# A change to a kernel

A Trainium2 kernel in raw Bass. Each change is traced through the code before it is run; then its result is given, and at the end why.

## The inputs

From the reference program:

~~~python
kernel_name = 'mk_lm_tower_d1_tok_ids2048_r4_0e961c'
~~~

The reference program's inputs, by name, type and shape:

~~~text
x: int32 [2, 1024]
L0_tok_emb_table: float32 [128, 512]
L0_tok_norm_weight: float32 [512]
L0_tok_proj_weight: float32 [512, 512]
L0_attn_wq: float32 [512, 512]
L0_attn_wk: float32 [512, 128]
L0_attn_wv: float32 [512, 128]
L0_attn_wo: float32 [512, 512]
L0_ffn_w_gate: float32 [2048, 512]
L0_ffn_w_up: float32 [2048, 512]
L0_ffn_w_down: float32 [512, 2048]
~~~

## The kernel

This version passes the check below. Parts that the changes do not touch are left out, as marked.

~~~python
import concourse.bass as bass
from concourse import mybir
from contextlib import ExitStack
ALU = mybir.AluOpType
ACT = mybir.ActivationFunctionType
AX = mybir.AxisListType
F32 = mybir.dt.float32
# ... lines 8 to 14 stand in the diff
HID = 2048
TOK = B * SEQ
DC = D // P
HC = HID // P
TILES = TOK // P
BLK = 256
TPB = BLK // P
BLOCKS = TOK // BLK
# ... lines 23 to 28 left out
CH = 1024
NCH = 24
SHIFT = 3 * CH
# ... lines 32 to 35 left out
POOL_HALVES = tuple(i for i in range(FIRST_HALVES, NCH) if i % 2 == 0)
EPS_RMS, EPS_LN = 1e-6, 1e-5
# ... lines 38 to 43 stand in the diff
YT_SLOT = (12, 20)
FIRST_SLOTS = dict(wo=(19, 21), ln=(21, 21), xhat=(21, 21), xn=(22, 23), fetch=(21, 22), m=(23, 3))
# ... lines 46 to 54 stand in the diff
    ctx = ExitStack()
    with ctx:
# ... lines 57 to 60 left out
        wbuf = sb("ffn_weights", 2 * NCH * CH + SHIFT, F16)
        gated = sb("gated_split", 2 * HC * BLK, F16)
        gth, gtl = (gated[:, i * HC * BLK:(i + 1) * HC * BLK].rearrange("p (j n) -> p j n", j=HC) for i in (0, 1))
        Wo = sb("wo_split", 2 * DC * D, F16)
# ... lines 65 to 80 left out
        ident = sb("ident", P, F32)
# ... lines 82 to 87 left out
        ag, g2, th = ([agth[:, (2 * i + j) * BLK:(2 * i + j + 1) * BLK] for j in (0, 1)] for i in (0, 1, 2))
# ... lines 89 to 91 left out
        sc = sb("scales", 64, F32)
        pm = sb("part_max", 64, F32)
        idx = sb("indices", 3 * TILES, I32)
        idx_x, idx_l, idx_g = (idx[:, i * TILES:(i + 1) * TILES] for i in range(3))
# ... lines 96 to 103 left out
        def dn_w(j, h):
            return half(16 + j // 2, h)[:, (j % 2) * D:(j % 2 + 1) * D]
        outs = [wbuf[:, NCH * 2 * CH + i * 1024:NCH * 2 * CH + (i + 1) * 1024].bitcast(F32) for i in range(2)]
        g32 = gated[:, :].bitcast(F32)
        t_proj = g32[:, 0:2048].rearrange("p (k n) -> p k n", k=DC)
        t_projc = g32[:, 2048:4096].rearrange("p (k n) -> p k n", k=DC)
        L0 = g32[:, 0:4096]
        a32 = act[:, :].bitcast(F32)
        t_w = a32[:, 0:3072].rearrange("p (k n) -> p k n", k=DC)
# ... lines 113 to 118 stand in the diff
        t_row = WT[:, 0:3072]
        t_q = WT[:, 0:2048]
# ... lines 121 to 132 left out
        t_junk = raw_pair(9).bitcast(F16)
        t_sq = raw_pair(8).bitcast(F16)
        t_diag32 = agth[:, 0:P]
# ... lines 136 to 145 left out
        t_xl = q0f[:, 1250:1266]
        t_xg = q0f[:, 1266:1282]
        t_ri = q0f[:, 1282:1298].bitcast(I32)
        t_rhi = q0f[:, 1298:1314].bitcast(I32)
        t_rlo = q0f[:, 1314:1330].bitcast(I32)
# ... lines 151 to 153 left out
        ps = ctx.enter_context(nc.psum_tensor("banks", [P, 8 * 512], F32))
        bank = [ps[:, i * 512:(i + 1) * 512] for i in range(8)]
        bank16 = [b.bitcast(F16) for b in bank]
        f_bank = bank[0:3]
        b_Q, b_S, b_PV, b_tail = bank16[3], bank[4:6], bank[6], bank[7]
        def tail(t):
            return f_bank[0] if t == 0 else b_tail
        x_in, emb_in, embT_in, nw_in, w_in, wo_in = (sem(n) for n in ("x_in", "emb_in", "embT_in", "nw_in", "wqkv_in", "wo_in"))
        proj_in = [sem(f"proj{i}_in") for i in range(DC)]
        ffn_in = [sem(f"ffn_pair{i}_in") for i in range(12)]
# ... lines 164 to 172 stand in the diff
        rows_in, mL_in, mG_in = ([sem(f"{n}{k}_in") for k in range(TPB)] for n in ("token_rows", "local_max", "group_max"))
        m_rdy, mstep = sem("m_ready"), sem("m_step")
# ... lines 175 to 186 left out
        s_q, s_k, s_v, s_wo, s_g, s_u, s_d = (col(8 + i) for i in range(7))
        r_q, r_k, r_v = (col(16 + i) for i in range(3))
        c_exp, c_vo, c_tanh, c_gu, c_out, c_a = (col(20 + i) for i in range(6))
        POWQ, POWV, POWWO, POWG, POWD = 40, 42, 43, 44, 47
        def pw(i):
            return sc[:, i:i + 1]
        block = ctx.enter_context(nc.Block())
        @block.sync
        def _(sp):
            sp.dma_start(idx_x, x_col).then_inc(x_in, 16)
            sp.dma_start(e_embT.rearrange("p (k u) -> p k u", k=DC), embT).then_inc(embT_in, 16)
            sp.dma_start(t_nw, nw).then_inc(nw_in, 16)
            for k in range(DC):
                sp.dma_start(t_proj[:, k, :], projT[k * P:(k + 1) * P, :]).then_inc(proj_in[k], 16)
            sp.dma_start(e_emb, emb).then_inc(emb_in, 16)
            sp.dma_start(t_w, wqkv).then_inc(w_in, 16)
            def load_pair(i):
                sp.dma_start(raw_pair(i), ffn_w[i]).then_inc(ffn_in[i], 16)
# ... lines 205 to 214 stand in the diff
            for i in range(8):
                load_pair(i)
            write_table(0)
            for k in range(TPB):
                for landed in (rows_in[k], mL_in[k], mG_in[k]):
                    sp.wait_ge(landed, 16)
            sp.wait_ge(tab["gu_sq"], 16)
            load_pair(8)
            load_pair(9)
            sp.wait_ge(tab["seen_mm"], 1)
            load_pair(10)
            sp.wait_ge(tab["wo_lo"], 1)
            load_pair(11)
            write_table(1)
            for t in range(TILES):
                sp.wait_ge(fin_rdy, t + 1)
                sp.dma_start(out[t * P:(t + 1) * P, :], outs[t % 2]).then_inc(stored[t % 2], 16)
            for k in range(TPB):
                sp.wait_ge(stored[k], 16 * BLOCKS)
        @block.gpsimd
        def _(pool):
            g = nc.gpsimd
# ... lines 237 to 242 stand in the diff
            pool.wait_ge(consts, 3)
            g.affine_select(out=t_tri[:, 0:512], in_=t_tri[:, 0:512], compare_op=ALU.is_ge, fill=0.0, base=0,
# ... lines 245 to 247 left out
            g.affine_select(out=ident[:, :], in_=ident[:, :], compare_op=ALU.not_equal, fill=1.0, base=0,
                            pattern=[[-1, P]], channel_multiplier=1).then_inc(consts, 1)
            g.memset(t_q, 0.0).then_inc(tab["zeroed"], 1)
            g.memset(t_kst, 0.0)
            kst = t_kst.rearrange("p (g c) -> p g c", g=KV)
            g.memset(Va3[:, :, 2 * HD:PVW], 1.0).then_inc(tab["zeroed"], 1)
            pool.wait_ge(tab["zeroed"], 2)
            g.memset(kst[:, :, MROW:MROW + 2], ONE_K).then_inc(tab["zeroed"], 1)
            for kk in (KstA[:, :], KstB[:, :], *KbA):
                g.memset(kk, 0.0)
# ... lines 258 to 265 stand in the diff
                    pool.wait_ge(h1_rdy, t - TPB + 1)
# ... lines 267 to 292 stand in the diff
                pool.wait_ge(ffn_in[i // 2], 16)
                if i == 16:
                    pool.wait_ge(tab["dn_scaled"], 1)
# ... lines 296 to 298 left out
            def phase(n, att, ffn, m):
                at = FIRST_SLOTS if n == 0 else LATER_SLOTS
                for s in range(SLOTS):
                    if ffn and 1 <= s <= HC:
# ... lines 303 to 305 left out
                        g.tensor_tensor(gtl[:, j, :], g2[j % 2], gth[:, j, :], ALU.subtract).then_inc(gt_lo, 1)
                    if att and 1 <= s <= UPB:
                        V = n * UPB + s - 1
                        pool.wait_ge(wt_hi, V + 1)
                        g.tensor_tensor(WTl[V % RING], E[V % RING][:, :], WTh[V % RING], ALU.subtract).then_inc(wt_lo, 1)
                    if att and 5 <= s < UPB + 5 and s % 2 == 1:
# ... lines 312 to 319 left out
                        g.tensor_tensor(yv, pv[:, :, 0:HD], pv[:, :, HD:2 * HD], ALU.add).then_inc(num_rdy, 1)
# ... lines 321 to 325 left out
                    for k in range(TPB):
                        t = n * TPB + k
                        if att and s == at["fetch"][k] and t + TPB < TILES:
                            if t + TPB == TILES // B:
                                pool.wait_ge(g_out[1], 16)
                                for i in range(4):
                                    pool.wait_ge(l_out[1][i], 16)
                            fetch_rows(t + TPB)
                            fetch_max(t + TPB)
                    if n == 1:
# ... lines 336 to 344 stand in the diff
            phase(BLOCKS, False, True, BLOCKS - 1)
        @block.scalar
        def _(actq):
            a = nc.scalar
            for k in range(DC):
                actq.wait_ge(proj_in[k], 16)
                a.activation(t_junk[:, 512 * k:512 * (k + 1)], t_proj[:, k, :], ACT.Copy, scale=-1.0 / D,
                             accum_out=t_pmean[:, k:k + 1]).then_inc(tab["pmean"], 1)
            actq.wait_ge(emb_in, 16)
            a.activation(t_junk[:, 2048:2560], e_emb, ACT.Square, accum_out=st[:, 0:1]).then_inc(tab["ssq"], 1)
            for i in range(4):
                actq.wait_ge(tab["counts"], i + 1)
                a.activation(cT[:, i * 512:(i + 1) * 512], bank[i], ACT.Copy, scale=C_UP).then_inc(tab["counts_ev"], 1)
# ... lines 358 to 365 stand in the diff
                actq.wait_ge(ffn_in[i], 16)
                src = raw_pair(i).rearrange("p (c m n) -> p m c n", c=2, m=2)
                for m in range(2):
                    u = 2 * i + m
                    if u >= 2:
                        actq.wait_ge(tab["gu_sq"], u - 1)
# ... lines 372 to 378 stand in the diff
            actq.wait_ge(tab["cols"], 1)
            actq.wait_ge(tab["zeroed"], 4)
            kv3 = bank[6][:, 0:256].rearrange("p (i g d) -> p i g d", i=2, d=HD)
            for c in (0, 2):
                a.activation(kst[:, :, c, :], kv3[:, 0], ACT.Copy, scale=r_k).then_inc(tab["kh"], 1)
            a.activation(Va3[:, :, 0:HD], kv3[:, 1], ACT.Copy, scale=r_v).then_inc(tab["vh"], 1)
            qt = t_q.rearrange("p (h c d) -> p h c d", h=HEADS, d=HD)
            actq.wait_ge(tab["qm"], 1)
            q3 = bank[7].rearrange("p (h d) -> p h d", d=HD)
            for c in (0, 1):
                a.activation(qt[:, :, c, :], q3, ACT.Copy, scale=r_q).then_inc(tab["qh"], 1)
# ... lines 390 to 395 stand in the diff
            a.activation(t_QT[:, 0:1024], bank16[6], ACT.Copy).then_inc(tab["qT_ev"], 1)
            actq.wait_ge(tab["scaled"], 1)
            a.activation(Wo[:, 0:DC * D], t_wo, ACT.Copy, scale=s_wo).then_inc(tab["wo_hi"], 1)
            actq.wait_ge(tab["kn"], 1)
            a.activation(KstA[0:64, :], bank16[5][0:64, :], ACT.Copy).then_inc(tab["kn_ev"], 1)
            actq.wait_ge(tab["kn_ev"], 1)
            a.activation(KstB[64:128, :], bank16[5][64:128, :], ACT.Copy).then_inc(tab["kn_ev"], 1)
            for i in range(2, 5):
                squares(i)
            for i in range(5, 8):
                squares(i)
            def split_high(i):
                actq.wait_ge(ffn_in[i // 2], 16)
                if i == 0:
                    actq.wait_ge(tab["gu_scaled"], 1)
                    for b in range(B):
                        actq.wait_ge(g_out[b], 16)
                if i == 16:
                    actq.wait_ge(tab["dn_scaled"], 1)
                if i >= 2:
                    actq.wait_ge(split_lo, i - 1)
                last = a.activation(half(i, 0)[:, 0:512], raw(i)[:, 0:512], ACT.Copy, scale=s_g if i < 16 else s_d)
# ... lines 418 to 420 left out
            def phase(n, att, ffn, m):
                at = FIRST_SLOTS if n == 0 else LATER_SLOTS
                for s in range(SLOTS):
                    if ffn and 1 <= s <= HC:
                        j = s - 1
                        i = m * HC + j
                        actq.wait_ge(gu_rdy, i + 1)
                        if i > 1:
                            actq.wait_ge(a_rdy, i - 1)
                        a.activation(th[j % 2], f_bank[j % 3][:, 0:BLK], ACT.Tanh, scale=c_tanh).then_inc(th_rdy, 1)
                    if att and s < UPB:
                        V = n * UPB + s
                        actq.wait_ge(scores, V + 1)
                        if V >= RING:
                            actq.wait_ge(wt_lo, V - RING + 1)
                        a.activation(E[V % RING][:, :], b_S[V % 2], ACT.Exp, scale=c_exp).then_inc(exp_done, 1)
                    if ffn and 1 <= s <= HC:
                        j = s - 1
                        actq.wait_ge(g2_rdy, m * HC + j + 1)
                        a.activation(gth[:, j, :], g2[j % 2], ACT.Copy).then_inc(gt_hi, 1)
                    if att and 1 <= s <= UPB:
                        V = n * UPB + s - 1
                        actq.wait_ge(w_rdy, V + 1)
                        if V >= RING:
                            actq.wait_ge(pv_rdy, V - RING + 1)
                        a.activation(WTh[V % RING], E[V % RING][:, :], ACT.Copy).then_inc(wt_hi, 1)
                    if att and 4 <= s < UPB + 4 and s % 2 == 0:
                        i = (s - 4) // 2
                        k, gp = divmod(i, 4)
                        actq.wait_ge(pv_rdy, n * UPB + 2 * i + 2)
                        t = n * TPB + k
                        if gp == 0 and t >= TPB:
                            actq.wait_ge(y_rdy, t - TPB + 1)
                        w = 2 * REP * PVW
                        a.activation(PVs[k][:, gp * w:(gp + 1) * w], b_PV[:, 0:w], ACT.Copy).then_inc(pv_ev, 1)
                    for k in range(TPB):
                        t = n * TPB + k
                        if att and s == YT_SLOT[k]:
                            actq.wait_ge(yt_rdy, t + 1)
                            if t > 0:
                                actq.wait_ge(wo_rdy, t)
                            a.activation(yT[:, 0:D], tail(t), ACT.Copy).then_inc(yt_hi, 1)
                        if att and s == at["xn"][k]:
                            actq.wait_ge(xt_rdy, t + 1)
                            if t == 0:
                                actq.wait_ge(tab["groups"], 2)
                                for i in range(4):
                                    actq.wait_ge(l_out[1][i], 16)
                            if n >= 2:
                                actq.wait_ge(gu_rdy, (n - 1) * HC)
                            a.activation(xTh[n % 2][:, :, k * P:(k + 1) * P], tail(t).rearrange("p (c n) -> p c n", c=DC),
                                         ACT.Copy, scale=X_UP).then_inc(xt_hi, 1)
# ... lines 473 to 483 left out
        def _(dve):
            v = nc.vector
            steps = [0]
            def link(ins):
                steps[0] += 1
                ins.then_inc(vstep, 1)
                dve.wait_ge(vstep, steps[0])
# ... lines 491 to 496 left out
            def rsqrt_pair(half_x, y0, tmp):
                for k in range(2):
                    last = v.tensor_scalar(tmp[k].bitcast(I32), half_x[k].bitcast(I32), 1, None, ALU.logical_shift_right)
                link(last)
                for k in range(2):
                    last = v.tensor_scalar(y0[k].bitcast(I32), tmp[k].bitcast(I32), -1.0, RSQRT_MAGIC, ALU.mult, ALU.add)
                link(last)
                for _ in range(NEWTON):
                    for k in range(2):
                        last = v.scalar_tensor_tensor(tmp[k], y0[k], y0[k], half_x[k], ALU.mult, ALU.mult)
                    link(last)
# ... lines 508 to 521 stand in the diff
                link(v.tensor_scalar(d.bitcast(I32), d.bitcast(I32), 0x7F800000, None, ALU.bitwise_and))
                link(v.reciprocal(sc[:, 60:60 + n], d))
            dve.wait_ge(x_in, 16)
            link(v.tensor_copy(t_xc, idx_x))
            dve.wait_ge(consts, 3)
            v.tensor_tensor(t_on.rearrange("p (t u) -> p t u", t=TILES),
                            t_iota_r.unsqueeze(1).broadcast_to([P, TILES, VOCAB]),
                            t_xc.unsqueeze(2).broadcast_to([P, TILES, VOCAB]), ALU.is_equal).then_inc(tab["onehot"], 1)
            dve.wait_ge(embT_in, 16)
            dve.wait_ge(nw_in, 16)
            v.tensor_tensor(t_eT, t_eT, t_nw.unsqueeze(2).broadcast_to([P, DC, VOCAB]), ALU.mult).then_inc(tab["eT"], 1)
            for k in range(DC):
                dve.wait_ge(tab["pmean"], k + 1)
                v.tensor_scalar(t_projc[:, k, :], t_proj[:, k, :], t_pmean[:, k:k + 1], None, ALU.add).then_inc(tab["projc"], 1)
            link(v.tensor_scalar(t_u256, t_u256, -1.0 / 256.0, None, ALU.mult))
            v.tensor_scalar(t_xg, t_xc, 8.0, None, ALU.mult)
            dve.wait_ge(consts, 6)
            v.tensor_scalar(t_uneg, id16[:, :], t_u256, None, ALU.mult)
# ... lines 540 to 548 stand in the diff
            for b in range(B):
                last = v.tensor_scalar(t_diag[:, b * P:(b + 1) * P], id16[:, :], t_rank[:, b:b + 1], None, ALU.mult)
            link(last)
            v.tensor_scalar(st[:, 25:26], t_u256, 1.0, None, ALU.mult).then_inc(tab["diag"], 1)
            dve.wait_ge(tab["p"], 1)
            link(v.bn_stats(st[:, 8:14], bank[4]))
            link(v.bn_aggr(st[:, 14:16], st[:, 8:14]))
            mean, var = st[:, 14:15], st[:, 15:16]
            v.tensor_scalar(st[:, 20:21], var, 0.5, None, ALU.mult)
            link(v.scalar_tensor_tensor(st[:, 16:17], mean, mean, var, ALU.mult, ALU.add))
# ... lines 559 to 574 stand in the diff
            link(last)
            link(v.tensor_reduce(t_rank, t_cmp.rearrange("p (b u) -> p b u", b=B), AX.X, ALU.add))
            for b in range(B):
                v.tensor_scalar(t_perm[:, b * P:(b + 1) * P], t_iota_r, t_rank[:, b:b + 1], None, ALU.is_equal).then_inc(tab["perm"], 1)
            dve.wait_ge(tab["seen_mm"], 1)
            link(v.tensor_scalar(t_ri, bank[1][:, 0:TILES], 1.0, None, ALU.subtract))
            v.tensor_scalar(t_rhi, t_ri, 4, None, ALU.logical_shift_right)
            link(v.tensor_scalar(t_rlo, t_ri, 15, 3, ALU.bitwise_and, ALU.logical_shift_left))
            v.tensor_tensor(idx_g, t_rhi, t_xg, ALU.add)
            link(v.tensor_tensor(t_xl, t_rlo, t_xl, ALU.add))
            v.tensor_tensor(idx_l, t_rhi, t_xl, ALU.add).then_inc(tab["index"], 1)
            kst = t_kst.rearrange("p (g c d) -> p g c d", g=KV, d=HD)
            kv3 = bank[6][:, 0:256].rearrange("p (i g d) -> p i g d", i=2, d=HD)
            dve.wait_ge(tab["kh"], 2)
            dve.wait_ge(tab["vh"], 1)
            v.scalar_tensor_tensor(kst[:, :, 1, :], kv3[:, 0], r_k, kst[:, :, 0, :], ALU.mult, ALU.subtract).then_inc(tab["kl"], 1)
# ... lines 591 to 599 stand in the diff
                v.tensor_copy(KbA[b][0:64, :], ps[0:64, o:o + 1024]).then_inc(tab["kb_ev"], 1)
                v.tensor_copy(KbB[b][64:128, :], ps[64:128, o:o + 1024]).then_inc(tab["kb_ev"], 1)
            key_table(0)
# ... lines 603 to 611 stand in the diff
                dve.wait_ge(tab["s_tab"], b + 1)
                v.tensor_copy(L[:, 0], S[:, 0]).then_inc(tab["scan"], 1)
# ... lines 614 to 621 stand in the diff
                link(v.memset(G[:, 0, :], NEG))
                dve.wait_ge(tab["scan"], 16 * b + 16)
                for j in range(1, 8):
                    last = v.tensor_tensor(G[:, j, :], G[:, j - 1, :], L[:, 15, j - 1, :], ALU.max)
# ... lines 626 to 654 stand in the diff
                if i in POOL_HALVES:
                    dve.wait_ge(split_hi_up, POOL_HALVES.index(i) + 1)
                if i > 0:
                    dve.wait_ge(split_lo, i)
                if i < 16:
                    v.scalar_tensor_tensor(half(i, 1)[:, 0:512], raw(i)[:, 0:512], s_g, half(i, 0)[:, 0:512],
                                           ALU.mult, ALU.subtract)
                    v.scalar_tensor_tensor(half(i, 1)[:, 512:1024], raw(i)[:, 512:1024], s_u, half(i, 0)[:, 512:1024],
                                           ALU.mult, ALU.subtract).then_inc(split_lo, 1)
                else:
                    v.scalar_tensor_tensor(half(i, 1), raw(i), s_d, half(i, 0), ALU.mult, ALU.subtract).then_inc(split_lo, 1)
            def place_max(t):
# ... lines 667 to 677 left out
                v.scalar_tensor_tensor(at[:, :, :, MROW + 1], mm, -1.0 / ONE_K, at[:, :, :, MROW], ALU.mult,
                                       ALU.subtract).then_inc(m_rdy, 1)
# ... lines 680 to 685 left out
            def store_rows(t):
# ... lines 687 to 690 left out
                v.scalar_tensor_tensor(outs[k], f_bank[1 + k], c_out, h1[t % 4], ALU.mult, ALU.add).then_inc(fin_rdy, 1)
            def phase(n, att, ffn, m):
                at = FIRST_SLOTS if n == 0 else LATER_SLOTS
                for s in range(SLOTS):
# ... lines 695 to 698 left out
                    if ffn and 1 <= s <= HC:
# ... lines 700 to 702 left out
                        v.scalar_tensor_tensor(ag[j % 2], th[j % 2], 1.0, f_bank[j % 3][:, 0:BLK], ALU.add,
                                               ALU.mult).then_inc(a_rdy, 1)
# ... lines 705 to 711 stand in the diff
                        t = n * TPB + s // UPT
# ... lines 713 to 725 left out
                    for k in range(TPB):
                        t = n * TPB + k
                        if att and s == YT_SLOT[k]:
                            dve.wait_ge(yt_hi, t + 1)
                            v.tensor_tensor(yT[:, D:2 * D], tail(t), yT[:, 0:D], ALU.subtract).then_inc(yt_lo, 1)
                        if att and s == at["ln"][k]:
                            dve.wait_ge(wo_rdy, t + 1)
                            if t == 0:
                                for i in range(4):
                                    dve.wait_ge(l_out[1][i], 16)
                            if t >= 4:
                                dve.wait_ge(fin_rdy, t - 3)
                            v.scalar_tensor_tensor(h1[t % 4], tail(t), c_vo, h0g[k], ALU.mult, ALU.add).then_inc(h1_rdy, 1)
# ... lines 739 to 748 left out
                        if att and s == at["xn"][k]:
                            dve.wait_ge(xt_hi, t + 1)
                            v.scalar_tensor_tensor(xTl[n % 2][:, :, k * P:(k + 1) * P], tail(t).rearrange("p (c n) -> p c n", c=DC),
                                                   X_UP, xTh[n % 2][:, :, k * P:(k + 1) * P], ALU.mult, ALU.subtract).then_inc(xt_lo, 1)
# ... lines 753 to 763 left out
                    if n == 1:
                        for i in SPLIT_NEXT.get(s - 1, ()):
# ... lines 766 to 772 stand in the diff
                    if n == 0 and s == DN_SCALE_SLOT:
# ... lines 774 to 780 left out
            store_rows(TILES - 1)
        @block.tensor
        def _(pe):
# ... lines 784 to 788 left out
            for q in range(4):
                b, top = divmod(q, 2)
                for e in range(4 * (top + 1)):
                    src = on[:, b * per + e, :]
# ... lines 793 to 799 left out
            for k in range(DC):
                pe.wait_ge(proj_in[k], 16)
                last = t.matmul(bank[4], t_eT[:, k, :], t_proj[:, k, :], start=k == 0, stop=k == DC - 1)
            last.then_inc(tab["p"], 1)
            for m in range(DC):
                for k in range(DC):
                    if m == 0:
                        pe.wait_ge(tab["projc"], k + 1)
                    last = t.matmul(bank[5][:, m * P:(m + 1) * P], t_projc[:, k, m * P:(m + 1) * P], t_eT[:, k, :],
                                    start=k == 0, stop=k == DC - 1)
# ... lines 810 to 815 stand in the diff
            pe.wait_ge(tab["diag"], 1)
            for b in range(B):
                o = bank[0][:, b * P:(b + 1) * P]
# ... lines 819 to 821 left out
            pe.wait_ge(w_in, 16)
            pe.wait_ge(tab["pcT_ev"], 1)
            for m in range(DC):
                last = t.matmul(bank[6][:, 0:256], t_pcT[:, m, :], t_w[:, m, 0:256], start=m == 0, stop=m == DC - 1)
            last.then_inc(tab["kv"], 1)
# ... lines 827 to 832 stand in the diff
                    last = t.transpose(bank16[5][a * STK:(a + 1) * STK, g * P:(g + 1) * P], t_kst[:, g * STK:(g + 1) * STK], id16[:, :])
            last.then_inc(tab["kn"], 1)
            def key_tables(b):
                for g in range(KV):
                    o = ps[:, (1 - b) * 1024 + g * P:(1 - b) * 1024 + (g + 1) * P]
                    for a in range(2):
                        last = t.matmul(o[a * STK:(a + 1) * STK], t_kst[:, g * STK:(g + 1) * STK], t_perm[:, b * P:(b + 1) * P],
                                        start=True, stop=True)
                last.then_inc(tab["kb"], 1)
# ... lines 842 to 847 stand in the diff
                    last = t.transpose(bank16[6 + i][:, p * P:(p + 1) * P], t_q[:, (8 * i + p) * P:(8 * i + p + 1) * P], id16[:, :])
                last.then_inc(tab["qT"], 1)
            pe.wait_ge(tab["index"], 1)
# ... lines 851 to 862 left out
            pe.wait_ge(tab["h0"], 1)
# ... lines 864 to 869 left out
            pe.wait_ge(tab["scan"], 16)
            for q in range(8):
# ... lines 872 to 877 stand in the diff
                if V > 0:
# ... lines 879 to 905 left out
            def phase(n, att, ffn, m):
                at = FIRST_SLOTS if n == 0 else LATER_SLOTS
                for s in range(SLOTS):
# ... lines 909 to 914 left out
                    for k in range(TPB):
# ... lines 916 to 923 left out
                        if att and s == at["wo"][k]:
                            pe.wait_ge(yt_lo, tl + 1)
                            if tl == 0:
                                pe.wait_ge(tab["wo_lo"], 1)
                            for c in range(DC):
                                yh, yl = (yT[:, i * D + c * P:i * D + (c + 1) * P] for i in (0, 1))
                                t.matmul(tail(tl), yh, Woh[:, c, :], start=c == 0, stop=False)
                                t.matmul(tail(tl), yh, Wol[:, c, :], start=False, stop=False)
                                last = t.matmul(tail(tl), yl, Woh[:, c, :], start=False, stop=c == DC - 1)
                            last.then_inc(wo_rdy, 1)
                        if att and s == at["xn"][k]:
                            pe.wait_ge(xn_rdy, tl + 1)
                            for c in range(DC):
                                last = t.transpose(tail(tl)[:, c * P:(c + 1) * P], xn[:, c * P:(c + 1) * P], ident[:, :])
# ... lines 938 to 944 stand in the diff
                        for u in range(*GRAM[s]):
# ... lines 946 to 948 left out
                            last = t.matmul(f_bank[2][:, 0:P], w, w, start=u == 0, stop=u == 63)
                        if s == max(GRAM):
                            last.then_inc(tab["gram"], 1)
                    if ffn and s < HC:
                        i = m * HC + s
                        if s == 0:
                            pe.wait_ge(xt_lo, m * TPB + TPB)
# ... lines 956 to 962 stand in the diff
                            pe.wait_ge(g2_rdy, i - 2)
                        if m == 0:
                            pe.wait_ge(split_lo, s + 1)
                        for up in range(2):
                            o = f_bank[s % 3][:, up * BLK:(up + 1) * BLK]
                            for c in range(DC):
# ... lines 969 to 971 left out
                                last = t.matmul(o, wl, xTh[m % 2][:, c, :], start=False, stop=c == DC - 1)
# ... lines 973 to 1031 left out
~~~

## The check

Each version is built for the chip and then run in the instruction-level simulator with its race detector on. The run must end, and the outputs must be finite and agree with the reference within bounds. A version can fail by a data race, a semaphore race, a deadlock, NaN or inf, wrong values, a read of memory that it has not written, or a refusal by the build. The simulator fills memory that was never written with NaN and refuses most reads of bytes that still belong to an earlier tile.

## Change 1, to the kernel above

~~~diff
--- before.py
+++ after.py
@@ -8,7 +8,6 @@
 F16 = mybir.dt.float16
 I32 = mybir.dt.int32
 U32 = mybir.dt.uint32
-ABSMAX = bass.bass_isa.ReduceOp.max
 P = 128
 B, SEQ, VOCAB, D = 2, 1024, 128, 512
 HEADS, KV, HD = 32, 8, 16
@@ -38,6 +37,7 @@
 NEG = -3.0e38
 X_UP = 2.0 ** 11
 C_UP = 32.0
+QKV_UP = 512.0
 ONE_K = 2.0 ** 14
 SEEN_MAX = 1.5
 TINY = 1e-30
@@ -46,9 +46,11 @@
 LATER_SLOTS = dict(wo=(13, 21), ln=(14, 21), xhat=(15, 21), xn=(16, 23), fetch=(18, 22), m=(22, 3))
 SPLIT_FIRST = {17: (0,), 19: (1, 2), 22: (3, 4)}
 SPLIT_NEXT = {**{s: (s + 5,) for s in range(17)}, 17: (22, 23)}
-FILL = {0: 3, 1: 3, 2: 3, 3: 2, 4: 2, 5: 2, 19: 4, 20: 4, 21: 8, 22: 8}
+FILL = {2: 3, 3: 2, 4: 2, 5: 2, 19: 4, 20: 4, 21: 8, 22: 8}
 GRAM = {s: (6 * (s - 6), min(64, 6 * (s - 5))) for s in range(6, 17)}
-DN_BOUND_SLOT, DN_RED_SLOT, DN_SCALE_SLOT = 18, 20, 22
+DN_BOUND_SLOT, DN_SUM_SLOT, DN_SCALE_SLOT = 18, 20, 22
+GU_SCALE_SLOT, GROUPS_SLOT = 1, 3
+PIECES = ((0, 5), (5, 10), (10, 14), (14, 16))
 RSQRT_MAGIC = float(0x5F3759DF - (1 << 22) - (1 << 31))
 NEWTON = 3
 def lm_block(nc, x_col, embT, emb, nw, projT, wqkv, wo, ffn_w, out, tok_tab, l_tab0, l_tab1, g_tab0, g_tab1):
@@ -113,6 +115,7 @@
         L1 = a32[:, 0:4096]
         t_wo = raw_pair(11)
         gpre = wbuf[:, 0:1024].bitcast(F32)
+        ones32 = act[:, 8192:8192 + 2 * P].bitcast(F32)
         e_emb, e_embT, e_pcT = (E[i][:, :] for i in range(3))
         t_eT = e_embT.rearrange("p (k u) -> p k u", k=DC)
         t_pcT = e_pcT.rearrange("p (k u) -> p k u", k=DC)
@@ -164,9 +167,10 @@
         consts, vstep = sem("consts"), sem("vector_step")
         tab = {n: sem("tab_" + n) for n in (
             "onehot", "counts", "counts_ev", "ssq", "pmean", "projc", "eT", "p", "pcT", "pcT_ev", "kv", "qm", "cols",
-            "h0", "kh", "vh", "kl", "vl", "qh", "qlow", "zeroed", "bounds", "reduced", "scaled", "wo_hi", "wo_lo", "nseen", "diag",
+            "h0", "kh", "vh", "kl", "vl", "qh", "qlow", "zeroed", "ones", "qkv_sq", "qkv_sum", "wo_sq", "wo_sum", "scaled",
+            "wo_hi", "wo_lo", "nseen", "diag",
             "key", "perm", "seen_mm", "index", "kn", "kn_ev", "kb", "kb_ev", "qT", "qT_ev", "s_tab", "scan", "groups",
-            "gu_sq", "gu_max", "gu_red", "gu_scaled", "gram", "dn_max", "dn_red", "dn_scaled", "xidx")}
+            "gu_sq", "gu_sum", "gu_scaled", "gram", "dn_diag", "dn_sum", "dn_scaled")}
         tok_out, g_out = sem("token_table_written"), [sem(f"group_table{b}_written") for b in range(2)]
         l_out = [[sem(f"local_table{b}_{i}_written") for i in range(4)] for b in range(2)]
         split_hi, split_hi_up, split_lo = sem("split_hi"), sem("split_hi_up"), sem("split_lo")
@@ -205,10 +209,9 @@
             def write_table(b):
                 l_dram = (l_tab0, l_tab1)[b].rearrange("(x r) h -> x (r h)", x=P)
                 g_dram = (g_tab0, g_tab1)[b].rearrange("(x j) h -> x (j h)", x=P)
-                for i in range(4):
-                    sp.wait_ge(tab["scan"], 16 * b + 4 * i + 4)
-                    sp.dma_start(l_dram[:, i * 1024:(i + 1) * 1024],
-                                 (L0, L1)[b][:, i * 1024:(i + 1) * 1024]).then_inc(l_out[b][i], 16)
+                for i, (lo, hi) in enumerate(PIECES):
+                    sp.wait_ge(tab["scan"], 16 * b + hi)
+                    sp.dma_start(l_dram[:, lo * 256:hi * 256], (L0, L1)[b][:, lo * 256:hi * 256]).then_inc(l_out[b][i], 16)
                 sp.wait_ge(tab["groups"], b + 1)
                 sp.dma_start(g_dram, gpre[:, b * 256:(b + 1) * 256]).then_inc(g_out[b], 16)
             sp.dma_start(t_wo, wo).then_inc(wo_in, 16)
@@ -237,6 +240,7 @@
             g.iota(t_iota_r, [[1, P]], base=0, channel_multiplier=0, allow_small_or_imprecise_dtypes=True)
             g.iota(t_u256, [[1, 1]], base=0, channel_multiplier=1, allow_small_or_imprecise_dtypes=True).then_inc(consts, 1)
             g.memset(t_tri, 1.0)
+            g.memset(ones32, 1.0).then_inc(tab["ones"], 1)
             g.memset(ident[:, :], 0.0)
             g.memset(id16[:, :], 0.0).then_inc(consts, 1)
             g.memset(t_one1, 1.0).then_inc(consts, 1)
@@ -258,8 +262,6 @@
             for kk in KbB:
                 last = g.memset(kk, 0.0)
             last.then_inc(tab["zeroed"], 1)
-            pool.wait_ge(tab["bounds"], 3)
-            g.partition_all_reduce(pm[:, 36:40], pm[:, 32:36], P, ABSMAX).then_inc(tab["reduced"], 1)
             def fetch_rows(t):
                 k = t % TPB
                 if t >= TPB:
@@ -267,26 +269,30 @@
                 g.indirect_dma_start(out=QG[k][:, :].bitcast(F32), out_offset=None, in_=tok_tab,
                                      in_offset=bass.IndirectOffsetOnAxis(ap=idx_x[:, t:t + 1].bitcast(U32), axis=0)
                                      ).then_inc(rows_in[k], 16)
-            def fetch_max(t):
+            def fetch_local(t):
                 k = t % TPB
-                if t >= TPB:
-                    pool.wait_ge(m_rdy, t - TPB + 1)
                 g.indirect_dma_start(out=mL[k][:, :], out_offset=None, in_=(l_tab0, l_tab1)[t * P // SEQ],
                                      in_offset=bass.IndirectOffsetOnAxis(ap=idx_l[:, t:t + 1].bitcast(U32), axis=0)
                                      ).then_inc(mL_in[k], 16)
+            def fetch_group(t):
+                k = t % TPB
                 g.indirect_dma_start(out=mG[k][:, :], out_offset=None, in_=(g_tab0, g_tab1)[t * P // SEQ],
                                      in_offset=bass.IndirectOffsetOnAxis(ap=idx_g[:, t:t + 1].bitcast(U32), axis=0)
                                      ).then_inc(mG_in[k], 16)
-            pool.wait_ge(tab["gu_max"], 1)
-            g.partition_all_reduce(pm[:, 44:46], pm[:, 40:42], P, ABSMAX).then_inc(tab["gu_red"], 1)
+            def fetch_max(t):
+                pool.wait_ge(m_rdy, t - TPB + 1)
+                fetch_local(t)
+                fetch_group(t)
             pool.wait_ge(tok_out, 16)
             pool.wait_ge(tab["index"], 1)
             fetch_rows(0)
             for i in range(4):
                 pool.wait_ge(l_out[0][i], 16)
+            fetch_local(0)
             pool.wait_ge(g_out[0], 16)
-            fetch_max(0)
-            fetch_max(1)
+            fetch_group(0)
+            fetch_local(1)
+            fetch_group(1)
             pool.wait_ge(tab["s_tab"], 2)
             fetch_rows(1)
             def split_high(i):
@@ -336,9 +342,6 @@
                         for i in SPLIT_NEXT.get(s, ()):
                             if i in POOL_HALVES:
                                 split_high(i)
-                    if n == 0 and s == DN_RED_SLOT:
-                        pool.wait_ge(tab["dn_max"], 1)
-                        g.partition_all_reduce(pm[:, 51:52], pm[:, 50:51], P, ABSMAX).then_inc(tab["dn_red"], 1)
             phase(0, True, False, 0)
             for n in range(1, BLOCKS):
                 phase(n, True, True, n - 1)
@@ -358,8 +361,10 @@
                 a.activation(t_seen[:, i * 512:(i + 1) * 512], bank[i], ACT.Sign,
                              accum_out=t_nseen[:, i:i + 1]).then_inc(tab["nseen"], 1)
             actq.wait_ge(w_in, 16)
-            a.activation(t_junk[:, 2560:3072].rearrange("p (k n) -> p k n", k=DC), t_w[:, :, 128:256], ACT.Square,
-                         accum_out=pm[:, 34:35]).then_inc(tab["bounds"], 1)
+            for i, (lo, hi) in enumerate(((256, 768), (0, 128), (128, 256))):
+                a.activation((act[:, 8448:8448 + 2048], t_junk[:, 2560:3072], t_junk[:, 3072:3584])[i]
+                             .rearrange("p (k n) -> p k n", k=DC), t_w[:, :, lo:hi], ACT.Square,
+                             accum_out=pm[:, 32 + i:33 + i]).then_inc(tab["qkv_sq"], 1)
             actq.wait_ge(tab["pcT"], 1)
             a.activation(e_pcT, bank[5], ACT.Copy).then_inc(tab["pcT_ev"], 1)
             def squares(i):
@@ -372,7 +377,7 @@
                     a.activation(t_sq[:, (2 + u % 2) * CH:(3 + u % 2) * CH].rearrange("p (c n) -> p c n", c=2), src[:, m],
                                  ACT.Square, accum_out=pm[:, u:u + 1]).then_inc(tab["gu_sq"], 1)
             actq.wait_ge(wo_in, 16)
-            a.activation(t_sq[:, 0:2 * CH], t_wo, ACT.Square, accum_out=pm[:, 35:36]).then_inc(tab["bounds"], 1)
+            a.activation(t_sq[:, 0:2 * CH], t_wo, ACT.Square, accum_out=pm[:, 35:36]).then_inc(tab["wo_sq"], 1)
             squares(0)
             kst = t_kst.rearrange("p (g c d) -> p g c d", g=KV, d=HD)
             actq.wait_ge(tab["kv"], 1)
@@ -390,6 +395,7 @@
             a.activation(t_h0, bank[4], ACT.Copy, scale=c_a).then_inc(tab["h0"], 1)
             squares(1)
             actq.wait_ge(tab["h0"], 1)
+            actq.wait_ge(tab["qh"], 2)
             actq.wait_ge(tab["qlow"], 1)
             a.dma_start(tok_tab, t_row.bitcast(F32)).then_inc(tok_out, 16)
             actq.wait_ge(tab["qT"], 1)
@@ -508,14 +514,9 @@
                     for k in range(2):
                         last = v.scalar_tensor_tensor(y0[k], tmp[k], 1.5, y0[k], ALU.subtract, ALU.mult)
                     link(last)
-            def powers(dst, src, n):
-                link(v.tensor_scalar(sc[:, 52:52 + n], pm[:, src:src + n], TINY, None, ALU.max))
-                link(v.tensor_scalar(sc[:, dst:dst + n].bitcast(I32), sc[:, 52:52 + n].bitcast(I32),
-                                     0x7F800000, None, ALU.bitwise_and))
-                link(v.reciprocal(sc[:, 56:56 + n], sc[:, dst:dst + n]))
-            def root_powers(dst, src, n):
+            def root_powers(dst, bound, n):
                 d = sc[:, dst:dst + n]
-                link(v.tensor_scalar(sc[:, 52:52 + n], pm[:, src:src + n], TINY, None, ALU.max))
+                link(v.tensor_scalar(sc[:, 52:52 + n], bound, TINY, None, ALU.max))
                 link(v.tensor_scalar(d.bitcast(I32), sc[:, 52:52 + n].bitcast(I32), 1, 0x7FC00000,
                                      ALU.logical_shift_right, ALU.bitwise_and))
                 link(v.tensor_scalar(d.bitcast(I32), d.bitcast(I32), float(127 << 22), None, ALU.add))
@@ -540,9 +541,6 @@
             link(v.tensor_scalar(t_xl, t_xc, 128.0, None, ALU.mult))
             dve.wait_ge(tab["ssq"], 1)
             link(v.tensor_scalar(st[:, 2:3], st[:, 0:1], 0.5 * EPS_RMS / D, 0.5 * EPS_RMS * EPS_RMS, ALU.mult, ALU.add))
-            dve.wait_ge(w_in, 16)
-            v.tensor_reduce(pm[:, 32:33], t_w[:, :, 256:768], AX.XY, ALU.max, apply_absolute_value=True)
-            v.tensor_reduce(pm[:, 33:34], t_w[:, :, 0:128], AX.XY, ALU.max, apply_absolute_value=True).then_inc(tab["bounds"], 1)
             dve.wait_ge(tab["nseen"], 4)
             link(v.tensor_reduce(t_rank, t_nseen.rearrange("p (b c) -> p b c", b=B), AX.X, ALU.add))
             v.tensor_scalar(t_key, t_rank, t_u256, None, ALU.add)
@@ -559,16 +557,11 @@
             link(v.tensor_scalar(st[:, 17:18], st[:, 16:17], 0.5, st[:, 2:3], ALU.mult, ALU.add))
             link(v.scalar_tensor_tensor(st[:, 21:22], st[:, 17:18], EPS_LN, st[:, 20:21], ALU.mult, ALU.add))
             rsqrt_pair((st[:, 17:18], st[:, 21:22]), (c_a, st[:, 24:25]), (st[:, 19:20], st[:, 23:24]))
-            dve.wait_ge(tab["reduced"], 1)
-            powers(POWQ, 36, 2)
-            root_powers(POWV, 38, 2)
-            v.tensor_scalar(sc[:, 8:10], sc[:, 56:58], 4.0, None, ALU.mult)
-            v.tensor_scalar(s_wo, sc[:, 61:62], 2.0 ** 14, None, ALU.mult)
-            link(v.tensor_scalar(s_v, sc[:, 60:61], 32.0, None, ALU.mult))
+            dve.wait_ge(tab["qkv_sum"], 1)
+            root_powers(POWQ, bank[2][:, 0:3], 3)
+            link(v.tensor_scalar(sc[:, 8:11], sc[:, 60:63], QKV_UP, None, ALU.mult))
             v.tensor_scalar(sc[:, 16:19], sc[:, 8:11], st[:, 24:25], None, ALU.mult).then_inc(tab["cols"], 1)
-            v.tensor_scalar(c_exp, pw(POWQ), pw(POWQ + 1), 2.0 ** -6, ALU.mult, ALU.mult)
-            v.tensor_scalar(c_vo, pw(POWV), pw(POWWO), 2.0 ** -19, ALU.mult, ALU.mult).then_inc(tab["scaled"], 1)
-            dve.wait_ge(tab["cols"], 1)
+            v.tensor_scalar(c_exp, pw(POWQ), pw(POWQ + 1), 0.25 / QKV_UP ** 2, ALU.mult, ALU.mult)
             dve.wait_ge(tab["key"], 1)
             for b in range(B):
                 last = v.tensor_scalar(t_cmp[:, b * P:(b + 1) * P], bank[0][:, b * P:(b + 1) * P], t_key[:, b:b + 1], None, ALU.is_gt)
@@ -591,9 +584,13 @@
             v.scalar_tensor_tensor(Va3[:, :, HD:2 * HD], kv3[:, 1], r_v, Va3[:, :, 0:HD], ALU.mult, ALU.subtract).then_inc(tab["vl"], 1)
             qt = t_q.rearrange("p (h c d) -> p h c d", h=HEADS, d=HD)
             q3 = bank[7].rearrange("p (h d) -> p h d", d=HD)
-            dve.wait_ge(tab["qh"], 2)
+            dve.wait_ge(tab["qh"], 1)
             v.scalar_tensor_tensor(qt[:, :, 2, :], q3, r_q, qt[:, :, 0, :], ALU.mult, ALU.subtract).then_inc(tab["qlow"], 1)
             dve.wait_ge(tab["zeroed"], 4)
+            dve.wait_ge(tab["wo_sum"], 1)
+            root_powers(POWWO, bank[0][:, 256:257], 1)
+            v.tensor_scalar(s_wo, sc[:, 60:61], 2.0 ** 14, None, ALU.mult)
+            v.tensor_scalar(c_vo, pw(POWV), pw(POWWO), 2.0 ** -14 / QKV_UP, ALU.mult, ALU.mult).then_inc(tab["scaled"], 1)
             def key_table(b):
                 o = (1 - b) * 1024
                 dve.wait_ge(tab["kb"], b + 1)
@@ -603,9 +600,6 @@
             dve.wait_ge(tab["qT"], 2)
             v.tensor_copy(t_QT[:, 1024:2048], bank16[7]).then_inc(tab["qT_ev"], 1)
             key_table(1)
-            dve.wait_ge(tab["wo_hi"], 1)
-            v.scalar_tensor_tensor(Wo[:, DC * D:2 * DC * D], t_wo, s_wo, Wo[:, 0:DC * D], ALU.mult,
-                                   ALU.subtract).then_inc(tab["wo_lo"], 1)
             def scan(b):
                 L = (L0, L1)[b].rearrange("p (i j h) -> p i j h", i=16, j=8)
                 S = ps[:, :].rearrange("p (h j i) -> p i j h", h=HEADS, j=8)
@@ -614,8 +608,6 @@
                 for i in range(1, 16):
                     dve.wait_ge(tab["scan"], 16 * b + i)
                     v.tensor_tensor(L[:, i], S[:, i], L[:, i - 1], ALU.max).then_inc(tab["scan"], 1)
-                    if b == 1 and i == 6:
-                        weight_scales()
             def prefix_groups(b):
                 L = (L0, L1)[b].rearrange("p (i j h) -> p i j h", i=16, j=8)
                 G = gpre[:, b * 256:(b + 1) * 256].rearrange("p (j h) -> p j h", j=8)
@@ -626,29 +618,30 @@
                     if j < 7:
                         link(last)
                 last.then_inc(tab["groups"], 1)
-            def weight_bounds():
-                dve.wait_ge(tab["gu_sq"], 16)
-                v.tensor_reduce(pm[:, 40:42], pm[:, 0:16].rearrange("p (i m) -> p m i", m=2), AX.X,
-                                ALU.max).then_inc(tab["gu_max"], 1)
+            def wo_low():
+                dve.wait_ge(tab["wo_hi"], 1)
+                v.scalar_tensor_tensor(Wo[:, DC * D:2 * DC * D], t_wo, s_wo, Wo[:, 0:DC * D], ALU.mult,
+                                       ALU.subtract).then_inc(tab["wo_lo"], 1)
             def weight_scales():
-                dve.wait_ge(tab["gu_red"], 1)
-                root_powers(POWG, 44, 2)
+                dve.wait_ge(tab["gu_sum"], 1)
+                link(v.tensor_reduce(pm[:, 44:46], f_bank[1][:, 0:16].rearrange("p (i m) -> p m i", m=2), AX.X, ALU.max))
+                root_powers(POWG, pm[:, 44:46], 2)
                 v.tensor_scalar(sc[:, 12:14], sc[:, 60:62], 2.0 ** 14, None, ALU.mult)
                 v.tensor_scalar(c_tanh, pw(POWG), 2.0 ** -26, None, ALU.mult)
                 v.tensor_scalar(c_gu, pw(POWG), pw(POWG + 1), None, ALU.mult).then_inc(tab["gu_scaled"], 1)
                 dve.wait_ge(tab["gu_scaled"], 1)
             def down_bound():
                 dve.wait_ge(tab["gram"], 1)
-                link(v.tensor_tensor(t_diag32, f_bank[2][:, 0:P], ident[:, :], ALU.mult))
-                v.tensor_reduce(pm[:, 50:51], t_diag32, AX.X, ALU.max).then_inc(tab["dn_max"], 1)
+                v.tensor_tensor(t_diag32, f_bank[2][:, 0:P], ident[:, :], ALU.mult).then_inc(tab["dn_diag"], 1)
             def down_scale():
-                dve.wait_ge(tab["dn_red"], 1)
-                root_powers(POWD, 51, 1)
+                dve.wait_ge(tab["dn_sum"], 1)
+                link(v.tensor_reduce(pm[:, 50:51], f_bank[2][:, P:2 * P], AX.X, ALU.max))
+                root_powers(POWD, pm[:, 50:51], 1)
                 v.tensor_scalar(s_d, sc[:, 60:61], 2.0 ** 14, None, ALU.mult)
-                v.tensor_scalar(c_out, c_gu, pw(POWD), 2.0 ** -11, ALU.mult, ALU.mult).then_inc(tab["dn_scaled"], 1)
+                v.tensor_scalar(c_out, c_gu, pw(POWD), 2.0 ** -18, ALU.mult, ALU.mult).then_inc(tab["dn_scaled"], 1)
             scan(0)
             prefix_groups(0)
-            weight_bounds()
+            wo_low()
             scan(1)
             def split_low(i):
                 dve.wait_ge(split_hi, i + 1)
@@ -705,7 +698,7 @@
                         dve.wait_ge(a_rdy, i + 1)
                         if i > 1:
                             dve.wait_ge(gt_lo, i - 1)
-                        v.scalar_tensor_tensor(g2[j % 2], f_bank[j % 3][:, BLK:2 * BLK], 2.0 ** -54, ag[j % 2],
+                        v.scalar_tensor_tensor(g2[j % 2], f_bank[j % 3][:, BLK:2 * BLK], 2.0 ** -47, ag[j % 2],
                                                ALU.mult, ALU.mult).then_inc(g2_rdy, 1)
                     if att and s < UPB:
                         V = n * UPB + s
@@ -766,7 +759,9 @@
                             split_low(i)
                     if n == 0 and s == 0:
                         place_max(1)
-                    if n == 0 and s == 2:
+                    if n == 0 and s == GU_SCALE_SLOT:
+                        weight_scales()
+                    if n == 0 and s == GROUPS_SLOT:
                         prefix_groups(1)
                     if n == 0 and s == DN_BOUND_SLOT:
                         down_bound()
@@ -810,6 +805,9 @@
             last.then_inc(tab["pcT"], 1)
             pe.wait_ge(tab["counts_ev"], 4)
             pe.wait_ge(tab["nseen"], 4)
+            pe.wait_ge(tab["qkv_sq"], 3)
+            pe.wait_ge(tab["ones"], 1)
+            t.matmul(bank[2][:, 0:3], ones32, pm[:, 32:35], start=True, stop=True).then_inc(tab["qkv_sum"], 1)
             for tl in range(TILES):
                 last = t.matmul(bank[1][:, tl:tl + 1], t_seen[:, tl * P:(tl + 1) * P], t_one1, start=True, stop=True)
             last.then_inc(tab["seen_mm"], 1)
@@ -827,6 +825,8 @@
             for m in range(DC):
                 last = t.matmul(bank[7], t_pcT[:, m, :], t_w[:, m, 256:768], start=m == 0, stop=m == DC - 1)
             last.then_inc(tab["qm"], 1)
+            pe.wait_ge(tab["wo_sq"], 1)
+            t.matmul(bank[0][:, 256:257], ones32, pm[:, 35:36], start=True, stop=True).then_inc(tab["wo_sum"], 1)
             pe.wait_ge(tab["kl"], 1)
             for g in range(KV):
                 for a in range(2):
@@ -842,6 +842,7 @@
             pe.wait_ge(tab["perm"], 2)
             key_tables(0)
             pe.wait_ge(tab["vl"], 1)
+            pe.wait_ge(tab["qh"], 2)
             pe.wait_ge(tab["qlow"], 1)
             for i in range(2):
                 for p in range(8):
@@ -872,6 +873,8 @@
                 last = score_bank(1, q)
             last.then_inc(tab["s_tab"], 1)
             pe.wait_ge(tab["scan"], 32)
+            pe.wait_ge(tab["gu_sq"], 16)
+            t.matmul(f_bank[1][:, 0:16], ones32, pm[:, 0:16], start=True, stop=True).then_inc(tab["gu_sum"], 1)
             def turn(V):
                 tl, gr = divmod(V, UPT)
                 pe.wait_ge(m_rdy, tl + 1)
@@ -938,7 +941,12 @@
                             last.then_inc(xt_rdy, 1)
                     if att and s == 23 and n + 1 < BLOCKS:
                         turn((n + 1) * UPB)
+                    if n == 0 and s == DN_SUM_SLOT:
+                        pe.wait_ge(tab["dn_diag"], 1)
+                        t.matmul(f_bank[2][:, P:2 * P], ones32, t_diag32, start=True, stop=True).then_inc(tab["dn_sum"], 1)
                     if n == 0:
+                        if s == GU_SCALE_SLOT + 1:
+                            pe.wait_ge(tab["gu_scaled"], 1)
                         for _ in range(FILL.get(s, 0)):
                             t.matmul(f_bank[1], id16[:, :], cT[:, 0:512], start=True, stop=True)
                     if n == 0 and s in GRAM:
@@ -956,7 +964,7 @@
                             if m > 0:
                                 pe.wait_ge(g2_rdy, i)
                         if s == 2 and m == 0:
-                            pe.wait_ge(tab["dn_max"], 1)
+                            pe.wait_ge(tab["dn_scaled"], 1)
                         if s in (1, 2) and m > 0:
                             pe.wait_ge(fin_rdy, (m - 1) * TPB + s)
                         if s >= 3:
~~~

### Trace

1. The hunks in order.
 - Header: `ABSMAX` goes; `QKV_UP`, new slots and `PIECES` arrive; FILL loses slots 0 and 1.
 - `ones32` takes act halves 8192..8447; semaphore names change.
 - `write_table` cuts its pieces by `PIECES`.
 - Pool loses three `partition_all_reduce` calls, gains one memset, and splits `fetch_max`.
 - Scalar engine: three Squares on `t_w` into pm 32..34, a `wo_sq` count, a `qh` wait.
 - Vector engine: `root_powers` for Q, K, V from bank 2 and for Wo from bank 0; the `qh` wait falls to 1; `wo_low`, `weight_scales` and `prefix_groups(1)` move; factors change.
 - Tensor engine: ones-matmuls into bank 2, bank 0, `f_bank[1]` and `f_bank[2]`.

2. Does anything overwrite `ones32`? `t_w` is a32 0..3071, halves 0..6143. `L1` is a32 0..4095, halves 0..8191. The new junk is 8448..10495. `ones32` covers 128 fp32 at 8192..8447, adjacent but disjoint. The declaration of `act` and its later views are left out, so other tenants cannot be checked. The writer is `g.memset(ones32, 1.0).then_inc(tab["ones"], 1)`, and the first matmul follows `pe.wait_ge(tab["ones"], 1)`.

3. Q, K, V bounds. The three Squares add 1 each to `qkv_sq`, and PE waits for 3. Column 32 holds 256:768 (Q), 33 holds 0:128 (K), 34 holds 128:256 (V). The matmul with a 128x128 block of ones puts the partition sum on every row of `bank[2][:, 0:3]`. Bank 2's earlier reads by the scalar engine end at `counts_ev` 3 and `nseen` 3, and PE waits for 4 of each. `root_powers(POWQ, ..., 3)` writes sc 40..42, 52..54 and 60..62 inside width 64, and `POWV` is 42. One PSUM input on the vector engine is legal. Bank 2 is written again by `key_tables(0)`, after `perm` 2, which follows the linked read.

4. Scales. Before, Q and K carried 4 each and `c_exp` 2^-6 = 0.25/16; now 512 each and 0.25/512^2. Before, `c_vo` was 2^-19 = 1/(32*2^14); now 2^-14/512. A projection of a vector of norm sqrt(512) = 22.6 by a column no longer than the Frobenius norm gives at most 22.6*512 = 11585, doubled by power rounding to 23170, below the fp16 limit of 65504. The larger gate and up bounds lower each product by up to about 2^3.5; 2^-54 becomes 2^-47 and `c_out` 2^-11 becomes 2^-18, a shift of 2^7 both ways. The values agree.

5. The removed `dve.wait_ge(tab["cols"], 1)`: who now orders the vector engine's reads of `r_k`? The scalar engine waits `cols` before raising `kh`, and the vector engine waits `kh` 2 before using `r_k`. The path is indirect but complete. The removed `w_in` wait covered only the removed reductions.

6. `dve.wait_ge(tab["qh"], 1)`: the vector engine reads slice c=0, which the first scalar copy wrote, and writes c=2; the second copy writes c=1. SBUF bytes are disjoint. Later readers gained `pe.wait_ge(tab["qh"], 2)` and `actq.wait_ge(tab["qh"], 2)`, which restore the lost part. Both engines, however, may now read bank 7 at once. The Trainium skill's PSUM page says the chip raises a collision even for two reads of one bank and quadrant. That is a chip hazard; the listed data race speaks of unordered accesses to the same memory, and two reads change nothing. This stays open as a risk, not a shown failure.

7. Wo bound. PE writes `bank[0][:, 256:257]` after `wo_sq`. Vector reads `bank[0][:, 0:256]` for `t_cmp` after `key`. Does an edge order that read before the write? PE's printed waits between are `w_in`, `pcT_ev` and `wo_sq`; the scalar engine raises `wo_sq` before its own `cols` wait. No such edge is printed. The bytes are disjoint: columns 0..255 against 256. `start=True` clears written-bits of the bank, not data, and the rank groups are complete. By bank this is an unordered write against a read. In time, PE must first run four 256-column and four 512-column projections and await the 2048-element Square of Wo, while the vector engine has about nine short links. Overlap looks unlikely, though unguaranteed. If the detector works by bank rather than by byte, this is a failure.

8. Cycle check for Wo. Vector waits `wo_sum`; PE raises it before waiting for `kl`, which vector raised earlier. Scalar reaches `wo_sq` before waiting `kv`. `scaled` follows `wo_sum`, then `wo_hi`, `kn_ev` and the remaining squares. Nothing in that chain waits backward. `s_wo` and `c_vo` read `sc[:, 60:61]` and powers that the links settle.

9. `wo_low` after `prefix_groups(0)`: SP waits `wo_lo` before `load_pair(11)`, which overwrites `t_wo`, so the later read is safe. SP needs `rows_in[1]`, which needs `s_tab` 2, which needs scan 16; all arise without `load_pair(11)`.

10. Gate bound. PE waits `scan` 32 and `gu_sq` 16, then writes `f_bank[1][:, 0:16]`; vector reads it in slot 1. FILL writes that bank first in slot 2, after `pe.wait_ge(tab["gu_scaled"], 1)`. FILL lost slots 0 and 1 for this. First use of `s_g` is split slot 17. The vector engine's slot 1 needs no PE work of slot 2 or later by the printed lines.

11. Down bound. `gram` ends in slot 16; `dn_diag` rises in vector slot 18; PE multiplies in slot 20 into `f_bank[2][:, P:2*P]`; vector reads in slot 22. A column sum of a diagonal matrix gives the diagonal on each row, and the maximum is then common to all rows. The gate matmul for j=2 waits `dn_scaled` before reusing the bank.

12. Tables and fetches. Scan thresholds are 5, 10, 14, 16, and columns are 0..1280, ..2560, ..3584, ..4096: whole coverage. First fetches run without the `m_rdy` wait, as t < 2 did before. `prefix_groups(1)` in slot 3 raises `groups` 2 long before slot 22, which needs it.

13. Weighing: no cycle, missing writer or wrong factor is visible. The riskiest places are bank 0 (step 7) and bank 7 (step 6), both disjoint in written bytes. The riskiest wholly new operand, `ones32`, is closed by `pe.wait_ge(tab["ones"], 1)`. A pass is the likelier forecast, with a PSUM conflict as the main alternative.

Verdict before the run: it passes the check (chance of passing: 63 in 100).

### Result

The version failed with a data race.

~~~text
PsumBankConflict: PSUM bank conflict (core 0): PE WRITE(banks) and the earlier DVE READ(banks) both use PSUM bank 0, partitions 0-31, and nothing orders them: the earlier instruction is DVE instruction #49 and engine PE is only synchronized with DVE instructions through #17.
Prior Instruction I-3178 : DVE TensorScalarPtr out=[dt.float32@token_rows0_set+256:[[1536, 128], [1, 128]]] in=[dt.float32@banks_set+128:[[4096, 128], [1, 128]], dt.float32@token_rows0_set+1217:[[1536, 128], [1, 1]]] op0=AluOpType.is_gt reverse0=False op1=AluOpType.bypass reverse1=False apply_transpose=False is_tensor_scalar_addr=False is_scalar_tensor_tensor=False is_tensor_tensor_scan=False negate_second_output=False  update:S[vector_step]++1
Current Instruction I-5688 :  PE Matmult wait:S[tab_wo_sq]>=1 out=[dt.float32@banks_set+256:[[4096, 128], [1, 1]]] in=[dt.float32@part_max_set+35:[[64, 128], [1, 1]], dt.float32@xnT_and_h1_set+4096:[[6144, 128], [1, 128]]] start_tensor_calc=True stop_tensor_calc=True tile_size=(128, 128) tile_position=(0, 0)  update:S[tab_wo_sum]++1
~~~

## Trying a fix

Step 7 found it: I-5688 is the `wo_sum` write of bank 0 column 256, I-3178 the `t_cmp` read (DVE #49, PE synchronized through #17). `perm` orders them. Likely left-out `key_tables(1)` needs `scaled` after the new bank 0 read; step 6's bank 7 reads need `qh` 2.

~~~diff
--- before.py
+++ after.py
@@ -585,5 +585,5 @@
             qt = t_q.rearrange("p (h c d) -> p h c d", h=HEADS, d=HD)
             q3 = bank[7].rearrange("p (h d) -> p h d", d=HD)
-            dve.wait_ge(tab["qh"], 1)
+            dve.wait_ge(tab["qh"], 2)
             v.scalar_tensor_tensor(qt[:, :, 2, :], q3, r_q, qt[:, :, 0, :], ALU.mult, ALU.subtract).then_inc(tab["qlow"], 1)
             dve.wait_ge(tab["zeroed"], 4)
@@ -827,4 +827,5 @@
             last.then_inc(tab["qm"], 1)
             pe.wait_ge(tab["wo_sq"], 1)
+            pe.wait_ge(tab["perm"], 2)
             t.matmul(bank[0][:, 256:257], ones32, pm[:, 35:36], start=True, stop=True).then_inc(tab["wo_sum"], 1)
             pe.wait_ge(tab["kl"], 1)
@@ -850,4 +851,5 @@
                 last.then_inc(tab["qT"], 1)
             pe.wait_ge(tab["index"], 1)
+            pe.wait_ge(tab["scaled"], 1)
             key_tables(1)
             def score_bank(b, q):
~~~

`perm` rises after the linked `t_cmp` reads and needs nothing from `wo_sum`. `scaled` follows the linked read of column 256 and needs only earlier PE work, so neither wait closes a cycle. Both `qh` copies run without a vector wait between them. The remaining risk is a later user of the `ones32` bytes in left-out lines, or another bank pair; a pass is likelier. Chance of passing: 77 in 100.

The patched version failed with a data race.

~~~text
RaceCondition: Single-core race (core 0)
WRITE(token_rows0) without proper synchronization with prior op READ(token_rows0) which is PE instruction #106, but this WRITE is only synchronized with PE instructions through #73. The current op is SDMA packets on SWDGE queue 0 (qPoolDynamic) engines 0,1,2,3,4,5,6,7,8,9,10,11,12,13,14,15 (#0 on engine 0).
Prior Instruction I-5723 :  PE Matmult out=[dt.float32@banks_set+264064:[[4096, 64], [1, 128]]] in=[dt.float16@token_rows0_set+2176:[[3072, 128], [1, 128]], dt.float16@token_rows1_set+1088:[[3072, 128], [1, 64]]] start_tensor_calc=True stop_tensor_calc=True tile_size=(128, 64) tile_position=(0, 64)  update:S[tab_kb]++1
[cut]
~~~

### A second try, on top of the first

The first fault, and its cause, are closed; a hidden one now shows. I-5723 is the last matmul of `key_tables(0)`: partition 64, column 1920 = 1024 + 7*128, raising `kb`. It reads `t_perm` in token_rows0, while a Pool-queue DMA, by its destination `fetch_rows(0)`, overwrites that tensor. PE is known through #73, short of #106; the rest is cut. The change removed `pool.wait_ge(tab["gu_max"], 1)`, which followed `scan(0)`, hence `key_table(1)` and both `kb` counts. `tok_out` and `index` do not cover them. The fetch needs all `t_perm` reads finished, including the `t_perm` half of `key_tables(1)`. `groups` at 1 comes after `key_table(1)`, `s_tab` 1 and `scan(0)` on the vector engine, restoring that coverage without a reduction. `fetch_rows(1)` still has `s_tab` 2.

~~~diff
--- before.py
+++ after.py
@@ -285,4 +285,5 @@
                 fetch_group(t)
             pool.wait_ge(tok_out, 16)
+            pool.wait_ge(tab["groups"], 1)
             pool.wait_ge(tab["index"], 1)
             fetch_rows(0)
~~~

`groups` 1 is raised by `prefix_groups(0)`, after both key tables and the first score table, so every `t_perm` read precedes the fetch. Its chain needs no fetched row, so no cycle arises. The second increment is ordered after the first on one engine. A left-out tenant of `ones32` or of a fetched buffer could still race, since the removed Pool waits may have covered more. Chance of passing: 77 in 100.

The patched version passed the check.

The run confirms an order from the table reads to `fetch_rows(0)`; no chip ran it. `groups` 1 adds more order than the `t_perm` reads need (`kb` 2): the first fetch again waits for `scan(0)`, as it did before the change. `qh` 2 reverses that relaxation. The `scaled` hunk was a guess at left-out lines. Its context prints `key_tables(1)` after the `index` wait, and no PE wait printed before that call follows the vector read of column 256, so the hunk has a ground; it was not tested alone. "needs only earlier PE work" is false: `scaled` also follows `qh` 2 and `zeroed` 4. The removed `gu_max` wait also followed `gu_sq` 16, which `groups` 1 does not.

## Why change 1 failed

PSUM order goes by bank and 32-partition quadrant, by the checker's message and the Trainium skill's PSUM page; disjoint columns do not help. Before the change no matmul of the Wo bound wrote bank 0, and the later writer `key_tables(1)`, whose call the first patch's context prints, comes after `key_tables(0)` in PE's own order and so after `perm`. A chip can be harmed (not run): when a PE write and a vector read overlap there, the page gives an error status and wrong data in the read, here the ranks.

The second fault has its own rule: a wait also protects operands that it does not name. Pool's `gu_max` wait served a reduction, yet it stood in front of `fetch_rows(0)` and came after `scan(0)` in the vector engine's order. With it went the only shown edge from the last table reads to the fetch that reuses their bytes.

The trace in hindsight. Step 7 found the exact pair and then let it go: "Overlap looks unlikely, though unguaranteed." No printed semaphore edge joined the two, and that decided it. Its "about nine short links" is also wrong: `diag` is the last vector count that PE is printed to wait for, and from there to the comparison the vector engine has five links for the variances, eight in `rsqrt_pair`, five in `root_powers` and one for the `QKV_UP` scaling, nineteen in all.

Step 6 misread the same rule: "the listed data race speaks of unordered accesses to the same memory". The vector read of bank 7 could meet the scalar engine's second copy, which the page calls a collision even between reads. The patched version waits for both copies; whether this checker objects to the pair was not tested alone.

Step 12 asked only about `m_rdy`: "First fetches run without the `m_rdy` wait, as t < 2 did before." It did not ask what the deleted `gu_max` wait had held back. The placement of `t_perm` is left out, so the overlap could not be read, but the lost order could.

To carry over. When a change puts a new matmul result in a PSUM bank, even in unused columns, list every other engine's access to that bank and quadrant and find a semaphore order for each, direct or through other engines; disjoint columns and likely timing order nothing. When it deletes a wait, list all later work on that engine that the wait also held back, and find another order for each access that still needs one.
